# A change to a kernel

A Trainium2 kernel in Tile. Each change is traced through the code before it is run; then its result is given, and at the end why.

## The inputs

From the reference program:

~~~python
kernel_name = 'mk_pixart_resid_d2_seqx_r4_76b3ec'
~~~

The reference program's inputs, by name, type and shape:

~~~text
x: float32 [1, 2048, 256]
ctx_1024: float32 [1, 1601, 256]
condB_tau: float32 [1]
fside_BxS2_0: float32 [1, 1601]
condB_pt: float32 [1]
_lenS2: int32 [1]
L0_xcond_Wq: float32 [256, 256]
L0_xcond_bq: float32 [256]
L0_xcond_Wk: float32 [256, 256]
L0_xcond_bk: float32 [256]
L0_xcond_Wv: float32 [256, 256]
L0_xcond_bv: float32 [256]
L0_xcond_Wo: float32 [256, 256]
L0_xcond_bo: float32 [256]
L0_ffn_router_w: float32 [8, 256]
L0_ffn_router_b: float32 [8]
L0_ffn_expert_w: float32 [8, 256, 256]
L0_ffn_expert_b: float32 [8, 256]
L1_xcond_W_a: float32 [256, 256]
L1_xcond_W_c: float32 [256, 512]
L1_ffn_slot_init: float32 [64, 256]
L1_ffn_w1: float32 [512, 128]
L1_ffn_b1: float32 [128]
L1_ffn_w2: float32 [128, 64]
L1_ffn_b2: float32 [64]
L1_ffn_tau: float32 [1]
L1_ffn_Wih: float32 [768, 256]
L1_ffn_Whh: float32 [768, 256]
L1_ffn_bih: float32 [768]
L1_ffn_bhh: float32 [768]
L1_ffn_wq: float32 [256, 64]
L1_ffn_bq: float32 [64]
L1_ffn_wk: float32 [256, 64]
L1_ffn_bk: float32 [64]
L1_ffn_wv: float32 [256, 256]
L1_ffn_bv: float32 [256]
L1_ffn_ln_g: float32 [256]
L1_ffn_ln_b: float32 [256]
L1_ffn_wvp: float32 [256, 256]
L1_ffn_bvp: float32 [256]
L1_ffn_wo: float32 [256, 256]
L1_ffn_bo: float32 [256]
~~~

## The kernel

This version passes the check below. Parts that the changes do not touch are left out, as marked.

~~~python
from contextlib import ExitStack
import numpy as np
import concourse.bass as bass
import concourse.tile as tile
from concourse import mybir
from concourse.masks import make_identity
from concourse._compat import with_exitstack
F32 = mybir.dt.float32
F32R = mybir.dt.float32r
BF16 = mybir.dt.bfloat16
I32 = mybir.dt.int32
AF = mybir.ActivationFunctionType
ALU = mybir.AluOpType
AX = mybir.AxisListType
PSUM = bass.MemoryType.PSUM
P = 128
T = 2048
D = 256
S = 1601
NT = T // P
LB = 512
NLB = T // LB
TPB = LB // P
NS = (S + P - 1) // P
H = 16
E = D // H
HP = 32
NG = 4
NE = 8
NSLOT = 64
NW = 64
NK = NW + 1
EPS = 1e-5
HR, W = 64, 3
ROW_OFF, ROW_SHIFT = W * E, W * E + 2
NROW = 3 * E + 4
VW = E + 1
SP = 1608
CH = SP // 4
DP = 13
PADDED = -3e38
def srows(i):
    return min(P, S - i * P)
@with_exitstack
# ... lines 45 to 51 stand in the diff
        n = src.shape[0] // rows
        t = pool.tile([rows, n, cols], F32, name=name + "_sb", **kw)
        (engine or nc.sync).dma_start(t, src.rearrange("(c p) n -> p c n", p=rows))
        return t
    def load_rows(pool, name, rows=P, engine=None):
        t = pool.tile([rows, a[name].shape[0]], F32, name=name + "_b")
        (engine or nc.gpsimd).dma_start(t, a[name].partition_broadcast(rows))
        return t
    ident = keep.tile([P, P], F32, name="ident")
    make_identity(nc, ident)
# ... lines 62 to 76 stand in the diff
        mv, rstd = stats
        nc.vector.tensor_scalar(
            dst[:, i, :], src[:, i, :], mv[:rows, i, 0:1], rstd[:rows, i : i + 1],
            ALU.subtract, ALU.mult,
        )
    def layer_norm(src, dst, n, rows=P):
        stats = layer_norm_stats(src, n, rows)
        for i in range(n):
            layer_norm_apply(src, dst, i, stats, rows)
    def transpose_block(xn, dst, ps_pool, tag):
        for c in range(2):
            ps = ps_pool.tile([P, LB], F32, tag=tag, name="tr_ps")
            for t in range(TPB):
                nc.tensor.transpose(
                    ps[:, t * P : (t + 1) * P], xn[:, t, c * P : (c + 1) * P], ident
                )
            if c == 0:
                nc.vector.tensor_copy(dst[:, c, :], ps)
            else:
                nc.scalar.copy(dst[:, c, :], ps)
    xnT = keep.tile([P, 2, LB], F32, name="xnT")
    ew = keep.tile([P, 2, NE * D], F32, name="expert_wT_sb")
    rw = keep.tile([P, 2, NE], F32, name="router_wT_sb")
    rb = keep.tile([P, NE], F32, name="router_b_b")
    eb = keep.tile([NE, D], F32, name="eb")
    rev = keep.tile([P, 1, NE], F32, name="rev")
    gate_0 = keep.tile([P, TPB, NE], F32, name="gate_0")
    def load_experts():
        nc.sync.dma_start(ew, a["expert_wT"].rearrange("(c p) n -> p c n", p=P))
# ... lines 106 to 112 stand in the diff
        full = [P, TPB, NE]
        for t in range(TPB):
            for c in range(2):
                nc.tensor.matmul(
                    ps[:, t, :], xT[:, c, t * P : (t + 1) * P], rw[:, c, :],
                    start=c == 0, stop=c == 1,
                )
        lg = pool.tile(full, F32, name="r_lg")
        nc.vector.tensor_tensor(lg, ps, rb.unsqueeze(1).to_broadcast(full), ALU.add)
        mx = pool.tile([P, TPB, 1], F32, name="r_mx")
        nc.vector.tensor_reduce(mx, lg, AX.X, ALU.max)
        d = pool.tile(full, F32, name="r_d")
        nc.vector.tensor_tensor(d, lg, mx.to_broadcast(full), ALU.subtract)
# ... lines 126 to 132 left out
        at = pool.tile([P, TPB, 1], F32, name="r_at")
        nc.vector.tensor_reduce(at, d, AX.X, ALU.max)
        nc.vector.tensor_tensor(gate, d, at.to_broadcast(full), ALU.is_equal)
        nc.vector.tensor_tensor(gate, gate, w.to_broadcast(full), ALU.mult)
        yield
    with (
        tc.tile_pool(name="att", bufs=1) as att,
        tc.tile_pool(name="dram", bufs=1, space=bass.MemoryType.DRAM) as dram,
        tc.tile_pool(name="ps_s", bufs=2, space=PSUM) as ps_s,
        tc.tile_pool(name="ps_a", bufs=1, space=PSUM) as ps_a,
        tc.manual_schedule(),
    ):
        kt_all = att.tile([P, NG, 2, SP], F32R, name="kt")
        kt = [kt_all[:, g] for g in range(NG)]
        v = att.tile([P, NS, H * VW + HP - VW + 1], F32, name="v")
        nq = 3
        qt = [att.tile([P, 2, LB], F32R, name=f"qt{n}") for n in range(nq)]
        ql = [att.tile([P, 2, LB], F32R, name=f"ql{n}") for n in range(nq)]
        hi_lo = [att.tile([P, LB], F32R, name=f"q{w}") for w in ("hi", "lo")]
        kb_all = att.tile([P, NG, 2, SP], BF16, name="kb")
        kb = [kb_all[:, g] for g in range(NG)]
        qb = [att.tile([P, 2, LB], BF16, name=f"qb{n}") for n in range(2)]
        one_two = [att.tile([P, LB], BF16, name=f"qp{w}") for w in range(2)]
# ... lines 156 to 159 left out
        q_rows = [
            [
                [dram.tile([P * W, LB], t, name=f"q_rows{b}{n}{t == BF16:d}") for n in range(2)]
# ... lines 163 to 166 left out
        def store_rows(rows, at, t, span=slice(None)):
            dst = rows.rearrange("(p w) s -> p w s", w=W)[:, at, span]
            src = raw(t)[:, span].unsqueeze(1)
            nc.sync.dma_start(dst, src.to_broadcast([P, dst.shape[1], dst.shape[2]]))
        def head_rows(rows, g, h):
            n = 2 * E * W
            at = h * HR * W + (g % 2) * n
            return rows[at : at + n, :].rearrange("(l r) s -> r l s", l=2)
        def fetch_rows(dst, rows, g):
            for h in range(2):
                nc.sync.dma_start(
                    raw(dst[h * HR : h * HR + W * E]), head_rows(rows, g, h)
                )
        def two():
            return ps_s.tile([P, 2, LB], F32, tag="psc", name="s_ps")
        def small():
            return ps_a.tile([P, LB], F32, tag="pa1", name="a1_ps")
        def big():
            return ps_a.tile([P, 2, LB], F32, tag="pa2", name="a2_ps")
        def turn(ps, src, t, c, n=P):
            nc.tensor.transpose(ps[:, t * P : (t + 1) * P], src[:, t, c * P : c * P + n], ident)
        def largest(u, banks=(2, 1)):
# ... lines 189 to 191 left out
            def scores(n, i):
                if n == 0:
                    kept["mx"] = att.tile([P, 2, TPB, 4, 2], F32, name="mx", bufs=2)
                m = min(banks[i % 2], 64 - n)
                flat = kept["mx"].rearrange("p a t c h -> p (a t c h)")
                if banks[i % 2] == 1:
                    ps = small().unsqueeze(1)
                else:
                    ps = two() if i % 2 else big()
                for k in range(m):
                    h, c = (n + k) % 2, (n + k) // 2 % 4
                    t, pl = (n + k) // 8 % 4, (n + k) // 32
                    rows = slice(h * HR, h * HR + ROW_SHIFT)
                    nc.tensor.matmul(
                        ps[:, k, :CH], qb[u % 2][rows, pl, t * P : (t + 1) * P],
                        kb[g][rows, pl, c * CH : (c + 1) * CH], start=True, stop=True,
                    )
                nc.vector.tensor_reduce(flat[:, n : n + m], ps[:, :m, :CH], AX.X, ALU.max)
# ... lines 210 to 214 left out
            def least():
                mx = kept["mx"]
                neg = att.tile([P, 2, TPB, 2], F32, name="neg", bufs=2)
                nsp = kept["nsp"] = att.tile([P, TPB, 2, 2, 2], F32, name="nsp", bufs=2)
# ... lines 219 to 226 left out
            def turned():
                ps = small()
                nsp = kept["nsp"]
                nT = att.tile([8, LB], F32, name="nT")
                for t in range(TPB):
                    nc.tensor.transpose(
                        ps[:8, t * P : (t + 1) * P],
                        nsp[:, t].rearrange("p a h w -> p (a h w)"), ident,
                    )
                nc.scalar.copy(nT, ps[:8, :])
                for pl in range(2):
                    for h in range(2):
                        r = h * HR + ROW_SHIFT
                        nc.sync.dma_start(
                            raw(q[r : r + 2, pl, :]),
                            nT[(pl * 2 + h) * 2 : (pl * 2 + h) * 2 + 2, :],
                        )
            yield None, least
            yield None, turned
        def first_part(hi, ps, bias):
# ... lines 247 to 253 stand in the diff
            cols = att.tile([P, 7], F32, name="cols")
            d = proj.tile([P, DP], F32, name="d")
            def load_ctx(engine, half, c):
                s0, sn = half * 2 * CH, (2 * CH, S - 2 * CH)[half]
                engine.dma_start(ctxT[:, c, s0 : s0 + sn], ctxT_in[:, c, s0 : s0 + sn])
            def load_x(engine, lb):
                ts = slice(lb * TPB, (lb + 1) * TPB)
                engine.dma_start(x_sb[:, ts, :], x_in[:, ts, :])
            nc.scalar.dma_start(cols, a["cols"])
            wk = load(proj, "WkT_h", D)
            load_ctx(nc.scalar, 0, 1)
            load_ctx(nc.sync, 0, 0)
# ... lines 266 to 270 left out
            wv = load(proj, "WvT", D)
            bk, bq, bv = cols[:, 0:2], cols[:, 2:4], cols[:, 4:6]
            nc.gpsimd.memset(ctxT[:, :, S:], 0.0)
# ... lines 274 to 277 left out
            tau4 = proj.tile([P, 1], F32, name="tau4")
            nc.vector.tensor_scalar_mul(tau4, cols[:, 6:7], 0.25)
            nc.vector.tensor_scalar_mul(bk, bk, tau4)
            nc.vector.tensor_scalar_mul(wk, wk, tau4)
            pick = x_sb[:, 3 * TPB : 3 * TPB + 2, :].rearrange("p t d -> p (t d)")
            pick = pick.bitcast(BF16).rearrange("p (k l r) -> p k l r", k=4, l=2)
            nc.vector.memset(pick, 0.0)
            picked = pick.rearrange("p k l (h r) -> p k l h r", h=2)
            from_ident = ident.rearrange("p (h r) -> p h r", h=2)
            for k, ws in enumerate(((0, 1), (2,), (0, 2), (1,))):
                for w in ws:
                    for pl in range(2):
                        nc.vector.tensor_copy(
                            picked[:, k, pl, :, w : W * E : W],
                            from_ident[:, :, pl * E : (pl + 1) * E],
                        )
            pick_off = proj.tile([2, P], BF16, name="pick_off")
            nc.vector.memset(pick_off, 0.0)
            at_off = slice(ROW_OFF, ROW_OFF + 2)
            nc.vector.tensor_copy(
# ... lines 298 to 303 stand in the diff
            off_b = proj.tile([P, 2, DP], BF16, name="off_b")
            off_rows = [dram.tile([4, P * DP], F32, name="off_rows0"),
                        dram.tile([2, P * DP], BF16, name="off_rows1")]
            idle = ew.rearrange("p c n -> p (c n)")
            off_r = idle[:2, 2 * SP : 2 * SP + SP // 2].bitcast(BF16)
            def offsets():
                nc.vector.tensor_scalar_mul(d, d, 0.25)
                nc.vector.memset(raw(off_t), 1.0)
                for off in (off_b, off_t):
                    nc.vector.tensor_copy(off[:, 0, :], d)
                    nc.vector.tensor_tensor(off[:, 1, :], d, raw(off)[:, 0, :], ALU.subtract)
                for rows, off in zip(off_rows[::-1], (off_b, off_t)):
                    nc.sync.dma_start(rows.rearrange("w (p j) -> p w j", p=P), raw(off))
                nc.sync.dma_start(off_r, off_rows[1][:, :SP])
# ... lines 318 to 325 left out
            khi = proj.tile([P, SP], F32R, name="khi")
            klo = proj.tile([P, SP], F32R, name="klo")
            k1 = proj.tile([P, SP], BF16, name="k1")
            k2 = proj.tile([P, SP], BF16, name="k2")
            khi_of = khi, idle[:, 0:SP].bitcast(F32R)
            klo_of = klo, idle[:, SP : 2 * SP].bitcast(F32R)
            def keys(n, half, part, ps):
                s0 = (half * 2 + part) * CH
                for c in range(2):
                    nc.tensor.matmul(
                        ps[:, part, :CH], wk[:, c, n * P : (n + 1) * P],
                        ctxT[:, c, s0 : s0 + CH], start=c == 0, stop=c == 1,
                    )
            def pieces(t, half):
                return t[:, half * 2 * CH : (half + 1) * 2 * CH].rearrange(
                    "p (k s) -> p k s", k=2
                )
            def first_keys(n, half, ps, hi):
                first_part(pieces(hi, half), ps[:, :, :CH], bk[:, n : n + 1])
            def second_keys(n, half, ps, hi, lo):
                second_part(
                    pieces(lo, half), pieces(hi, half), ps[:, :, :CH], bk[:, n : n + 1]
                )
            def store_search_keys(n, span=slice(None)):
                store_rows(k_rows[n], slice(0, 2), k1, span)
                store_rows(k_rows[n], slice(2, 3), k2, span)
            def fetch_search_keys(g):
                fetch_rows(kb[g], k_rows[g // 2], g)
            def spread(g):
                hi, lo = khi_of[g // 2], klo_of[g // 2]
                for w, t in ((1, hi), (2, hi), (0, lo)):
                    for h in range(2):
                        for pl in range(2):
                            f = h * HR + (2 * (g % 2) + pl) * E
                            nc.sync.dma_start(
# ... lines 361 to 381 stand in the diff
                def stats():
                    rstd_of.append(layer_norm_stats(xb, TPB))
                yield stats
                for half in range(2):
                    def norm(half=half):
                        for t in range(half * 2, half * 2 + 2):
                            layer_norm_apply(xb, xn, t, rstd_of[0])
                    yield norm
                for c in range(2):
                    def turned(c=c):
                        ps = small()
                        for t in range(TPB):
                            turn(ps, xn, t, c)
                        nc.scalar.copy(xnT[:, c, :], ps)
                    yield turned
                for n in range(2):
                    def project(n=n):
                        ps = small()
                        for c in range(2):
                            nc.tensor.matmul(
                                ps, wq[:, c, n * P : (n + 1) * P], xnT[:, c, :],
# ... lines 403 to 410 stand in the diff
                        for t in (one_two, hi_lo):
                            second_part(t[1], t[0], ps, b)
                        store_queries(lb, n)
                    yield project
            def store_queries(lb, n):
                search, rows = q_rows[1][lb % 2][n], q_rows[0][lb % 2][n]
                store_rows(search, slice(0, W, 2), one_two[0])
# ... lines 418 to 423 stand in the diff
                    s0 = (half * 2 + part) * CH
                    for k, t in enumerate((k1, k2)):
                        nc.tensor.matmul(
                            ps[:, part, :CH], pick[:, k, pl, :], t[:, s0 : s0 + CH],
                            start=k == 0, stop=False,
                        )
                    nc.tensor.matmul(
                        ps[:, part, :CH], pick_off, off_r[:, s0 : s0 + CH],
                        start=False, stop=True,
                    )
                dst = pieces(kb[0][:, pl, :], half)
                if scalar:
                    nc.scalar.copy(dst, ps[:, :, :CH])
                else:
                    nc.vector.tensor_copy(dst, ps[:, :, :CH])
            kept_q = []
            def pick_queries(ps, b):
                first_part(one_two[0], ps, b)
                second_part(one_two[1], one_two[0], ps, b)
                kept_q.append((ps, b))
                pick_keys(1, 0, True)
                to = big()
                for pl in range(2):
                    for k in range(2):
                        nc.tensor.matmul(
                            to[:, pl, :], pick[:, 2 + k, pl, :], one_two[k],
                            start=k == 0, stop=k == 1,
                        )
                nc.scalar.activation(qb[0][:, 0, :], to[:, 0, :], AF.Identity, bias=ones)
                nc.vector.tensor_scalar_add(qb[0][:, 1, :], to[:, 1, :], ones)
            def residual(lb):
                for t in range(lb * TPB, (lb + 1) * TPB):
                    nc.gpsimd.tensor_tensor(x_sb[:, t, :], x_sb[:, t, :], bo, ALU.add)
# ... lines 457 to 459 left out
            def fill(u):
# ... lines 461 to 463 left out
                for h in range(2):
                    src = head_rows(rows, g, h).rearrange("(e w) l s -> e w l s", w=W)
                    nc.sync.dma_start(
                        raw(ql[u % nq][h * HR : h * HR + W * E : W]), src[:, W - 1]
# ... lines 468 to 472 left out
            ps_of = [two() for _ in range(2)]
            for part in range(2):
                keys(0, 0, part, ps_of[0])
            first_keys(0, 0, ps_of[0], k1)
            second_keys(0, 0, ps_of[0], k1, k2)
            for part in range(2):
                keys(0, 1, part, ps_of[1])
            first[1]()
            first[2]()
            first_keys(0, 1, ps_of[1], k1)
            second_keys(0, 1, ps_of[1], k1, k2)
            store_search_keys(0)
            first[3]()
            first[4]()
            pick_keys(0, 0, False)
            first_keys(0, 0, ps_of[0], khi)
            second_keys(0, 0, ps_of[0], khi, klo)
            first[5]()
# ... lines 491 to 500 stand in the diff
                fetch_offsets(off_rows[0], kt_all, 0, 1)
                fetch_offsets(off_rows[1], kb_all, 1, NG)
                fill_search(1)
                fetch_search_keys(1)
                fill(1)
                spread(1)
                fetch_offsets(off_rows[0], kt_all, 1, NG)
# ... lines 508 to 532 stand in the diff
                for g in (2, 3):
# ... lines 534 to 544 stand in the diff
            fill_search(2)
            load_x(nc.sync, 1)
        with (
            tc.tile_pool(name="att2", bufs=2) as att2,
            tc.tile_pool(name="esp", bufs=5) as esp,
            tc.tile_pool(name="ps_o", bufs=1, space=PSUM) as ps_o,
        ):
            nat_of = {}
            wo = load(att2, "WoT", D, bufs=1)
            bo = att2.tile([P, D], F32, name="bo", bufs=1)
            nc.sync.dma_start(bo, a["bo"].partition_broadcast(P))
            def bias():
                bvr = att2.tile([P, 2, P], F32, tag="osb", name="bvr")
                for c in range(2):
                    nc.vector.tensor_copy(bvr[:, c, :], bv[:, c : c + 1].to_broadcast([P, P]))
                ps = small()
# ... lines 561 to 568 left out
            LEAD, PER, NSL = 6, 22, 2 * NS
# ... lines 570 to 573 left out
            def finish(u, acc):
                lb, g = divmod(u, NG)
                osb = att2.tile([P, TPB, P], F32, name="osb")
                nc.scalar.copy(osb.rearrange("p t q -> p (t q)"), acc)
                if g == 0:
                    nat_of[lb] = att2.tile([P, TPB, D], F32, name="nat", bufs=1)
                nat = nat_of[lb]
                def rows():
                    ps = small()
# ... lines 583 to 586 left out
                    nc.vector.reciprocal(rec, ps[:, :, :, E : E + 1])
                    nc.vector.tensor_tensor(
                        nat[:, :, g * NG * E : (g + 1) * NG * E].rearrange(
                            "p t (j r) -> p t j r", r=E
                        ),
                        ps[:, :, :, 0:E], rec.to_broadcast([P, TPB, NG, E]), ALU.mult,
# ... lines 593 to 596 left out
                aT = att2.tile([P, 2, LB], F32, name="aT", bufs=1)
                for c in range(2):
                    def turned(c=c):
                        ps = small()
                        for t in range(TPB):
                            turn(ps, nat, t, c)
                        nc.scalar.copy(aT[:, c, :], ps)
                    yield turned
                for half in range(2):
                    def out_half(half=half):
                        ps = small().rearrange("p (t d) -> p t d", t=2)
                        for tt in range(2):
                            t = half * 2 + tt
# ... lines 610 to 614 left out
                        xs = x_sb[:, lb * TPB + half * 2 : lb * TPB + half * 2 + 2, :]
                        nc.vector.tensor_tensor(xs, xs, ps, ALU.add)
                    yield out_half
            def block_0():
                steps = list(block(0))[:5]
                routed = []
                def begin():
                    ps = small()[:, : TPB * NE].rearrange("p (t e) -> p t e", e=NE)
                    routed.append(route(xnT, ps, att2, gate_0))
                    next(routed[0])
                return steps + [begin, lambda: next(routed[0])]
            def weigh(u, i, acc, es):
                n = srows(i)
                for j in range(NG):
                    h = (u % NG) * NG + j
                    nc.tensor.matmul(
                        acc[HP * j : HP * (j + 1), :], v[:n, i, h * VW : h * VW + HP],
                        es[j // 2][:n, j % 2, :], start=i == 0, stop=i == NS - 1,
                    )
                if i == NS - 1:
# ... lines 635 to 637 left out
            for u in range(NU):
                acc = None
                for i in range(NS):
                    if (u, i) == (0, 1):
                        later.append(bias)
# ... lines 643 to 648 left out
                    if u % NG == 0 and i == 2 and u // NG + 1 < NLB:
                        later.extend(block(u // NG + 1))
                        later.append(lambda lb=u // NG + 1: residual(lb))
                    n = srows(i)
                    es = []
                    for pl in range(2):
                        slot = (u * NS + i) * 2 + pl
                        one = two_banks = None
                        ready = later and slot >= free
                        if done < due(slot) and ahead and not (ready and done + 1 > due(slot)):
# ... lines 659 to 665 left out
                        if pl == 0 and two_banks:
                            two_banks()
                        ps = two()
                        for k, q in enumerate((qt, ql)):
                            for h in range(2):
                                rows = slice(h * HR, h * HR + NROW)
                                nc.tensor.matmul(
                                    ps[:n, h, :], kt[u % NG][rows, pl, i * P : i * P + n],
                                    q[u % nq][rows, pl, :], start=k == 0, stop=k == 1,
                                )
                        e = esp.tile([P, 2, LB], F32, name="es")
                        nc.scalar.activation(e[:n], ps[:n], AF.Exp)
                        es.append(e)
                        if pl == 1:
# ... lines 680 to 686 left out
                            shift.pop(0)()
                        elif ready and (not two_banks or slot > free or len(later) > 6):
                            later.pop(0)()
                            free = slot + (2 if len(later) > 3 else 3)
                    if i == 0:
                        acc = ps_o.tile([P, LB], F32, tag="po", name="acc")
                    before = (u, i, acc, es)
                if u + nq < NU:
                    assert u % NG != 1 or len(later) < 2, (u, len(later))
                    fill(u + nq)
                    fill_search(u + nq)
            weigh(*before)
            while later:
# ... lines 700 to 705 stand in the diff
    si_pool = ctx.enter_context(tc.tile_pool(name="ps_si", bufs=1, space=PSUM))
    ctx.enter_context(tc.manual_schedule())
    def bank(shape, name):
        return ps_pool.tile(shape, F32, tag="ps", name=name)
    ctx_sb = late.tile([P, NS, D], F32, name="ctx_sb")
    nfull = S // P
    nc.sync.dma_start(
        ctx_sb[:, :nfull, :], a["ctx"][: nfull * P, :].rearrange("(i p) d -> p i d", p=P)
    )
    nc.sync.dma_start(ctx_sb[: S - nfull * P, nfull, :], a["ctx"][nfull * P :, :])
    wa = load(late, "W_aT", D)
    wc = load(late, "W_cT", D)
    sT = load(late, "slotT", NSLOT)
# ... lines 719 to 723 left out
    wsk = load(late, "wk", D // 4)
    wsv = load(late, "wv", D)
    wvp = load(late, "wvp", D)
    wout = load(late, "wo", D)
    slen_i = late.tile([P, 1], I32, name="slen_i")
# ... lines 729 to 735 left out
    nc.gpsimd.dma_start(s_nat, a["slot"])
# ... lines 737 to 748 left out
    def normed(lb, xn, xT):
        xb = x_sb[:, lb * TPB : (lb + 1) * TPB, :]
        stats = layer_norm_stats(xb, TPB)
        yield
        for t in range(TPB):
            layer_norm_apply(xb, xn, t, stats)
        yield
        for c in range(2):
            ps = bank([P, LB], "tr_ps")
            for t in range(TPB):
                nc.tensor.transpose(
                    ps[:, t * P : (t + 1) * P], xn[:, t, c * P : (c + 1) * P], ident
                )
            nc.scalar.copy(xT[:, c, :], ps)
            yield
    turned_of, gate_of = {0: xnT}, {0: gate_0}
    def turned_gate(lb):
        gate = gate_of[lb]
        ps = bank([NE, LB], "g_ps")
        for t in range(TPB):
            nc.tensor.transpose(ps[:, t * P : (t + 1) * P], gate[:, t, :], ident)
        gT = moe.tile([NE, LB], F32, name="gT")
        nc.scalar.copy(gT, ps)
        return gT
    def front(lb):
        xn = moe.tile([P, TPB, D], F32, name="xn2")
        xT = moe.tile([P, 2, LB], F32, name="xT2")
        yield from normed(lb, xn, xT)
        turned_of[lb] = xT
        ps = bank([P, TPB, NE], "r_ps")
        gate_of[lb] = moe.tile([P, TPB, NE], F32, name="r_gate")
        yield from route(xT, ps, moe, gate_of[lb])
    def experts(lb):
        xT, gate = turned_of[lb], gate_of[lb]
        xb = x_sb[:, lb * TPB : (lb + 1) * TPB, :]
        gT = None
        for t in range(TPB):
            tok = slice(t * P, (t + 1) * P)
            for pair in range(NE // 2):
# ... lines 788 to 803 left out
            if t % 2:
                ps = y_pool.tile([P, 2, D], F32, tag="y", name="eb_ps")
                for k in range(2):
                    tok = slice((t - 1 + k) * P, (t + k) * P)
# ... lines 808 to 811 left out
    def window():
# ... lines 813 to 816 left out
        hi = late.tile([P, 1], F32, name="hi")
        nc.vector.tensor_scalar(hi, pt, 16.0, slen, ALU.add, ALU.min)
# ... lines 819 to 821 left out
        base_i = late.tile([P, 1], I32, name="base_i")
        nc.vector.tensor_copy(base_i, base)
        nc.vector.tensor_copy(base, base_i)
        at_i = late.tile([NW, 1], I32, name="at_i")
        nc.gpsimd.iota(at_i, pattern=[[0, 1]], base=0, channel_multiplier=1)
        at = late.tile([NW, 1], F32, name="at")
        nc.vector.tensor_copy(at, at_i)
        nc.vector.tensor_tensor(at, at, base[:NW, :], ALU.add)
        nc.vector.tensor_copy(at_i, at)
        ew_w = late.tile([NW, D], F32, name="ew_w")
        nc.gpsimd.indirect_dma_start(
            ew_w, None, a["ctx"], bass.IndirectOffsetOnAxis(ap=at_i, axis=0)
        )
        yield
        def in_window(pos, n, name):
            t = late.tile([P, n], F32, name=name)
            nc.vector.tensor_scalar(t, pos, lo, None, ALU.is_ge)
            nc.vector.scalar_tensor_tensor(t, pos, hi, t, ALU.is_le, ALU.mult)
# ... lines 840 to 846 left out
        posr_i = late.tile([P, NW], I32, name="posr_i")
# ... lines 848 to 860 left out
        row_i = late.tile([P, NS], I32, name="row_i")
        nc.gpsimd.iota(row_i, pattern=[[P, NS]], base=0, channel_multiplier=1)
        row = late.tile([P, NS], F32, name="row")
        nc.vector.tensor_copy(row, row_i)
        ins = in_window(row, NS, "ins")
        gs = gauss(row, NS, "gs")
# ... lines 867 to 873 left out
        ps = bank([P, 2, NW], "eT_ps")
        for c in range(2):
            nc.tensor.transpose(ps[:, c, :], ew_w[:, c * P : (c + 1) * P], ident[:NW, :NW])
# ... lines 877 to 880 left out
        ps = bank([1, D], "out_ps")
        for i in range(NS):
            n = srows(i)
            nc.tensor.matmul(
                ps, gs[:n, i : i + 1], ctx_sb[:n, i, :], start=i == 0, stop=i == NS - 1
# ... lines 886 to 889 left out
        ps = bank([P, 2], "oT_ps")
# ... lines 891 to 897 left out
        ps = bank([P, 2, NW], "m_ps")
# ... lines 899 to 908 left out
        ps = bank([NK, D], "ew_ps")
# ... lines 910 to 915 left out
    def windowed(lb):
        xb = x_sb[:, lb * TPB : (lb + 1) * TPB, :]
        full = [P, TPB, NK]
        xn = moe.tile([P, TPB, D], F32, name="xn3")
        xT = moe.tile([P, 2, LB], F32, name="xT3")
        yield from normed(lb, xn, xT)
        m, neg, nout, evw = ready["window"]
        ps = bank(full, "s3_ps")
# ... lines 924 to 942 left out
        ps = bank([NK, LB], "t3_ps")
        for t in range(TPB):
            nc.tensor.transpose(ps[:, t * P : (t + 1) * P], sc[:, t, :], ident)
        scT = moe.tile([NK, LB], F32, name="scT")
        nc.scalar.copy(scT, ps)
        yield
        for half in range(2):
            ps = bank([P, 2, D], "o3_ps")
            for tt in range(2):
                tok = slice((half * 2 + tt) * P, (half * 2 + tt + 1) * P)
# ... lines 953 to 960 left out
            xs = xb[:, half * 2 : half * 2 + 2, :]
            nc.gpsimd.tensor_tensor(xs, xs, th, ALU.add)
            yield
    xn4 = slot.tile([P, NT, D + 1], F32, name="xn4")
    nc.gpsimd.memset(xn4[:, :, D : D + 1], 1.0)
    aT = slot.tile([NSLOT + 1, T], F32, name="aT4")
    psi = si_pool.tile([NSLOT, D + 1], F32, name="si_ps")
    hidden = {}
    def slots():
        smT = slot.tile([P, 2, 1], F32, name="smT")
# ... lines 971 to 976 left out
        ps = bank([P, 1], "b1_ps")
# ... lines 978 to 981 left out
        brz = slot.tile([NSLOT, 2 * D], F32, name="brz")
        nc.vector.tensor_tensor(brz, bih[:, 0 : 2 * D], bhh[:, 0 : 2 * D], ALU.add)
        ps = bank([NSLOT, 2 * D], "rz_ps")
# ... lines 985 to 990 left out
        hn = slot.tile([NSLOT, D], F32, name="hn")
        ps = bank([NSLOT, D], "hn_ps")
# ... lines 993 to 999 left out
    def weights(lb):
        tl = slice(lb * TPB, (lb + 1) * TPB)
        full = [P, TPB, NSLOT]
        xb = xn4[:, tl, 0:D]
        xT = moe.tile([P, 2, LB], F32, name="xT4")
        yield from normed(lb, xb, xT)
        ps = bank([P, LB], "h_ps")
        for c in range(2):
            nc.tensor.matmul(ps, w1[:, c, :], xT[:, c, :], start=c == 0, stop=c == 1)
        hT = moe.tile([P, LB], F32, name="hT")
        nc.scalar.activation(hT, ps, AF.Gelu, bias=b1)
        yield
        ps = bank(full, "l_ps")
# ... lines 1013 to 1021 left out
        rest = moe.tile(full, F32, name="rest")
        for t in range(TPB):
            nc.vector.max(mx8[:, t, :], lg[:, t, :])
            nc.vector.match_replace(rest[:, t, :], mx8[:, t, :], lg[:, t, :], -3e38)
        yield
        nc.vector.tensor_tensor(rest, rest, lg, ALU.not_equal)
# ... lines 1028 to 1032 left out
        nc.vector.tensor_tensor(lg, lg, rest, ALU.mult)
# ... lines 1034 to 1043 left out
        ps = bank([NSLOT + 1, LB], "at_ps")
        for t in range(TPB):
            nc.tensor.transpose(ps[:, t * P : (t + 1) * P], alpha[:, t, :], ident)
        nc.scalar.copy(aT[:, lb * LB : (lb + 1) * LB], ps)
# ... lines 1048 to 1059 left out
    for lb in range(NLB):
        beside = [front(lb + 1) if lb + 1 < NLB else None]
        if lb == 0:
            beside += [after(window(), slots())]
        else:
            beside += [windowed(lb - 1), weights(lb - 2) if lb > 1 else None]
        beside = in_turn(*beside)
        for n, _ in enumerate(experts(lb)):
            for _ in range(1 if n % 2 == 0 else 2):
                next(beside, None)
        for _ in beside:
            pass
    for _ in in_turn(windowed(NLB - 1), weights(NLB - 2)):
        pass
    for _ in weights(NLB - 1):
        pass
# ... lines 1076 to 1082 stand in the diff
        for c in range(2):
            nc.tensor.transpose(
                ps[:, c, :], src[:, c * P : (c + 1) * P], ident[:NSLOT, :NSLOT]
            )
        t = slot.tile([P, 2, NSLOT], F32, name=name)
        nc.vector.tensor_copy(t, ps)
        return t
    siT = turned(si, "siT")
    brz, hn = hidden["gates"]
    psz = bank([NSLOT, 2 * D], "rz_ps")
    psn = bank([NSLOT, D], "in_ps")
    for ps, span in ((psz, slice(0, 2 * D)), (psn, slice(2 * D, 3 * D))):
        for c in range(2):
            nc.tensor.matmul(
                ps, siT[:, c, :], wih[:, c, span], start=c == 0, stop=c == 1
            )
# ... lines 1099 to 1105 stand in the diff
    nc.scalar.activation(hn, hn, AF.Tanh)
    sn = slot.tile([NSLOT, D], F32, name="sn")
    nc.vector.tensor_tensor(sn, s_nat, hn, ALU.subtract)
    nc.vector.tensor_tensor(sn, sn, rz[:, D : 2 * D], ALU.mult)
    nc.vector.tensor_tensor(sn, sn, hn, ALU.add)
    snT = turned(sn, "snT")
    qk = []
    for wt, b, name in ((wsq, bsq, "q4"), (wsk, bsk, "k4")):
        ps = bank([NSLOT, NSLOT], name + "_ps")
        for c in range(2):
            nc.tensor.matmul(ps, wt[:, c, :], snT[:, c, :], start=c == 0, stop=c == 1)
        t = slot.tile([NSLOT, NSLOT], F32, name=name)
        nc.vector.tensor_scalar_add(t, ps, b)
        qk.append(t)
# ... lines 1120 to 1122 left out
    v4 = slot.tile([NSLOT, D], F32, name="v4")
    nc.vector.tensor_tensor(v4, psv, bsv, ALU.add)
    ps = bank([NSLOT, NSLOT], "qk_ps")
    nc.tensor.matmul(ps, qk[0], qk[1], start=True, stop=True)
    nmx = slot.tile([NSLOT, 1], F32, name="nmx4")
    nc.vector.tensor_reduce(nmx, ps, AX.X, ALU.max, negate=True)
    scale = float((D // 4) ** -0.5)
    nc.vector.tensor_scalar_mul(nmx, nmx, scale)
    pa = slot.tile([NSLOT, NSLOT], F32, name="pa4")
    ssum = slot.tile([NSLOT, 1], F32, name="ssum")
    nc.scalar.activation(pa, ps, AF.Exp, bias=nmx, scale=scale, accum_out=ssum)
    nc.vector.reciprocal(ssum, ssum)
    nc.vector.tensor_scalar_mul(pa, pa, ssum)
    ps = bank([NSLOT, NSLOT], "pt_ps")
    nc.tensor.transpose(ps, pa, ident[:NSLOT, :NSLOT])
    paT = slot.tile([NSLOT, NSLOT], F32, name="paT")
    nc.vector.tensor_copy(paT, ps)
    ps = bank([NSLOT, D], "sc_ps")
    nc.tensor.matmul(ps, paT, v4, start=True, stop=True)
    y = slot.tile([NSLOT, 1, D], F32, name="y4")
# ... lines 1143 to 1148 left out
    ps = bank([NSLOT, D], "sv_ps")
    for c in range(2):
        nc.tensor.matmul(ps, yT[:, c, :], wvp[:, c, :], start=c == 0, stop=c == 1)
    sv = slot.tile([NSLOT, D], F32, name="sv")
    nc.vector.tensor_tensor(sv, ps, bvp, ALU.add)
    svT = turned(sv, "svT")
    ps = bank([NSLOT, D], "s2_ps")
# ... lines 1156 to 1159 left out
    for t2 in range(NT // 2):
        ps = bank([P, 2, D], "f_ps")
# ... lines 1162 to 1166 left out
        o = moe.tile([P, 2, D], F32, name="o", bufs=3)
        tl = slice(t2 * 2, t2 * 2 + 2)
        nc.vector.tensor_tensor(o, x_sb[:, tl, :], ps, ALU.add)
        nc.sync.dma_start(o_out[:, tl, :], o)
def lay_out(i):
    c = np.ascontiguousarray
    def heads(wT):
        n = wT.shape[0]
        return wT.reshape(n, 2, 4, 2, E).transpose(0, 1, 3, 2, 4).reshape(n, D)
# ... lines 1176 to 1183 left out
    got = {
        "x": i["x"][0],
        "ctx": i["ctx_1024"][0],
        "ctxT": i["ctx_1024"][0].T,
# ... lines 1188 to 1198 left out
        "expert_wT": i["L0_ffn_expert_w"].transpose(2, 0, 1).reshape(D, NE * D),
# ... lines 1200 to 1202 left out
        "slot": i[f + "slot_init"],
# ... lines 1204 to 1215 left out
        "wk": i[f + "wk"],
        "bsk": i[f + "bk"][:, None],
        "wv": i[f + "wv"],
# ... lines 1219 to 1242 left out
~~~

## The check

Each version is built for the chip and then run in the instruction-level simulator with its race detector on. The run must end, and the outputs must be finite and agree with the reference within bounds. A version can fail by a data race, a semaphore race, a deadlock, NaN or inf, wrong values, a read of memory that it has not written, or a refusal by the build. The simulator fills memory that was never written with NaN and refuses most reads of bytes that still belong to an earlier tile. Tile gives a tile its slot at its first write; tiles of one tag take their slots in the order in which the code first writes them, while other ready work may be reordered; a deadlock over slots is found when the kernel is built. The race detector takes semaphore waits and drains, with what follows from them, as order. Queue order serves between TensorE's matmuls and transposes, except in the row-tile case below; on another engine it does not order a compute instruction's write after an earlier compute instruction's read, whatever the distance. It also counts as data races, when nothing orders them, two engines on one PSUM bank and 32-partition quadrant, reads included; two matmuls from different row tiles of one tiling mode into one bank and quadrant; and two Pool instructions in which different Q7 cores both read or both write the same 16 partitions, the cores being counted from each operand's start partition. A wait on an engine's compute instruction covers its earlier compute instructions. Most reads of SBUF or PSUM bytes last written under another tensor's name are refused, padding included.

## Change 1, to the kernel above

~~~diff
--- before.py
+++ after.py
@@ -45,7 +45,7 @@
 def body(ctx: ExitStack, tc: tile.TileContext, a: dict, out: bass.AP):
     nc = tc.nc
     keep = ctx.enter_context(tc.tile_pool(name="keep", bufs=1))
-    work = ctx.enter_context(tc.tile_pool(name="work", bufs=4))
+    work = [ctx.enter_context(tc.tile_pool(name="work", bufs=1))]
     x_sb = keep.tile([P, NT, D], F32, name="x_sb")
     def load(pool, name, cols, engine=None, rows=P, **kw):
         src = a[name]
@@ -62,15 +62,15 @@
     mhalf = keep.tile([P, 4], F32, name="mhalf")
     nc.gpsimd.memset(mhalf, -0.5)
     def layer_norm_stats(src, n, rows=P):
-        stats = work.tile([P, 4, 6], F32, name="ln_stats")
-        mv = work.tile([P, 4, 2], F32, name="ln_mv")
+        stats = work[0].tile([P, 4, 6], F32, name="ln_stats")
+        mv = work[0].tile([P, 4, 2], F32, name="ln_mv")
         for i in range(n):
             nc.vector.bn_stats(stats[:rows, i, :], src[:, i, :])
         for i in range(n):
             nc.vector.bn_aggr(mv[:rows, i, :], stats[:rows, i, :])
-        ve = work.tile([P, 4], F32, name="ln_ve")
+        ve = work[0].tile([P, 4], F32, name="ln_ve")
         nc.vector.tensor_scalar_add(ve[:rows, :n], mv[:rows, :n, 1], EPS)
-        rstd = work.tile([P, 4], F32, name="ln_rstd")
+        rstd = work[0].tile([P, 4], F32, name="ln_rstd")
         nc.gpsimd.tensor_tensor(rstd[:rows, :n], ve[:rows, :n], mhalf[:rows, :n], ALU.pow)
         return mv, rstd
     def layer_norm_apply(src, dst, i, stats, rows=P):
@@ -106,7 +106,7 @@
         nc.sync.dma_start(rw, a["router_wT"].rearrange("(c p) n -> p c n", p=P))
         nc.sync.dma_start(rb, a["router_b"].partition_broadcast(P))
         nc.sync.dma_start(eb, a["expert_b"])
-        rev_i = work.tile([P, 1, NE], I32, name="rev_i", bufs=1)
+        rev_i = work[0].tile([P, 1, NE], I32, name="rev_i", bufs=1)
         nc.gpsimd.iota(rev_i, pattern=[[0, 1], [-1, NE]], base=NE, channel_multiplier=0)
         nc.vector.tensor_copy(rev, rev_i)
     def route(xT, ps, pool, gate):
@@ -247,7 +247,10 @@
             nc.scalar.activation(hi, ps, AF.Identity, bias=bias)
         def second_part(lo, hi, ps, bias):
             nc.vector.scalar_tensor_tensor(lo, ps, bias, raw(hi), ALU.add, ALU.subtract)
-        with tc.tile_pool(name="proj", bufs=1) as proj:
+        with (
+            tc.tile_pool(name="proj", bufs=1) as proj,
+            tc.tile_pool(name="ps_x", bufs=1, space=PSUM) as ps_x,
+        ):
             ctxT = proj.tile([P, 2, SP], F32, name="ctxT")
             ctxT_in = a["ctxT"].rearrange("(c p) s -> p c s", p=P)
             x_in = a["x"].rearrange("(t p) d -> p t d", p=P)
@@ -298,6 +301,13 @@
                 pick_off.rearrange("p (h r) -> p h r", h=2)[:, :, at_off],
                 ident[:2, :2].unsqueeze(1).to_broadcast([2, 2, 2]),
             )
+            units = x_sb[:, 3 * TPB + 2, :]
+            less_f = proj.tile([P, P], F32R, name="less_f")
+            less_b = units[:, 0 : P // 2].bitcast(BF16)
+            more_b = units[:, P // 2 : P].bitcast(BF16)
+            nc.vector.tensor_scalar_mul(less_f, ident, -1.0)
+            nc.vector.tensor_scalar_mul(less_b, ident, -1.0)
+            nc.vector.tensor_copy(more_b, ident)
             ones = proj.tile([P, 1], F32, name="ones")
             nc.vector.tensor_reduce(ones, from_ident[:, :, at_off], AX.XY, ALU.add)
             off_t = proj.tile([P, 4, DP], F32R, name="off_t")
@@ -361,21 +371,18 @@
                                 raw(kt[g][h * HR + w : h * HR + W * E : W, pl, :]),
                                 raw(t[f : f + E, :]),
                             )
-            def values(i0, i1):
-                ps = two()
-                for i in range(i0, i1):
-                    n = srows(i)
-                    for c in range(2):
-                        nc.tensor.matmul(
-                            ps[:n, i - i0, :D], ctxT[:, c, i * P : i * P + n], wv[:, c, :],
-                            start=c == 0, stop=c == 1,
-                        )
-                for i in range(i0, i1):
-                    n = srows(i)
-                    nc.scalar.copy(
-                        v[:n, i, : H * VW].rearrange("p (h r) -> p h r", r=VW)[:, :, :E],
-                        ps[:n, i - i0, :D].rearrange("p (h r) -> p h r", r=E),
-                    )
+            def values(i):
+                ps = single()
+                n = srows(i)
+                for c in range(2):
+                    nc.tensor.matmul(
+                        ps[:n, :D], ctxT[:, c, i * P : i * P + n], wv[:, c, :],
+                        start=c == 0, stop=c == 1,
+                    )
+                nc.scalar.copy(
+                    v[:n, i, : H * VW].rearrange("p (h r) -> p h r", r=VW)[:, :, :E],
+                    ps[:n, :D].rearrange("p (h r) -> p h r", r=E),
+                )
             def block(lb):
                 xb = x_sb[:, lb * TPB : (lb + 1) * TPB, :]
                 rstd_of = []
@@ -403,8 +410,8 @@
                                 start=c == 0, stop=c == 1,
                             )
                         b = bq[:, n : n + 1]
-                        if lb == 0 and n == 0:
-                            pick_queries(ps, b)
+                        if lb == 0:
+                            (all_parts if n else pick_queries)(ps, b)
                             return
                         for t in (one_two, hi_lo):
                             first_part(t[0], ps, b)
@@ -418,6 +425,34 @@
                 store_rows(search, slice(1, 2), one_two[1])
                 store_rows(rows, slice(0, 2), hi_lo[0])
                 store_rows(rows, slice(2, 3), hi_lo[1])
+            def take(ps, weights, part, stop=True):
+                nc.tensor.matmul(
+                    ps, weights, part, start=False, stop=stop, skip_group_check=True
+                )
+            def all_parts(ps, b):
+                for t in (one_two, hi_lo):
+                    first_part(t[0], ps, b)
+                take(ps, less_b, one_two[0])
+                first_part(one_two[1], ps, b)
+                take(ps, more_b, one_two[0], False)
+                take(ps, less_f, hi_lo[0])
+                first_part(hi_lo[1], ps, b)
+                store_queries(0, 1)
+            turns = []
+            def single():
+                turns.append(0)
+                if len(turns) % 2:
+                    return ps_x.tile([P, LB], F32, tag="px", name="x_ps")
+                return small()
+            def pick_piece(c, pl):
+                ps = single()[:, :CH]
+                s0 = c * CH
+                for k, t in enumerate((k1, k2)):
+                    nc.tensor.matmul(
+                        ps, pick[:, k, pl, :], t[:, s0 : s0 + CH], start=k == 0, stop=False
+                    )
+                nc.tensor.matmul(ps, pick_off, off_r[:, s0 : s0 + CH], start=False, stop=True)
+                nc.scalar.copy(kb[0][:, pl, s0 : s0 + CH], ps)
             def pick_keys(half, pl, scalar):
                 ps = big()
                 for part in range(2):
@@ -491,10 +526,14 @@
             def rest_of_first():
                 first_part(hi_lo[0], *kept_q[0])
                 first_keys(0, 1, ps_of[1], khi)
+                take(kept_q[0][0], less_f, hi_lo[0])
+                first_part(hi_lo[1], *kept_q[0])
+                store_queries(0, 0)
             def seconds_of_first():
-                second_part(hi_lo[1], hi_lo[0], *kept_q[0])
-                store_queries(0, 0)
-                second_keys(0, 1, ps_of[1], khi, klo)
+                for part in range(2):
+                    s0 = (2 + part) * CH
+                    take(ps_of[1][:, part, :CH], less_f, khi[:, s0 : s0 + CH])
+                first_keys(0, 1, ps_of[1], klo)
                 spread(0)
             def fetch_first():
                 fill(0)
@@ -508,25 +547,29 @@
             rest = [
                 rest_of_first,
                 seconds_of_first,
-                lambda: pick_keys(0, 1, True),
-                lambda: pick_keys(1, 1, True),
+                *(lambda c=c: pick_piece(c, 1) for c in range(4)),
                 fetch_first,
                 first[6],
             ]
-            def other_keys(half):
-                ps_of[half] = two()
-                keys(1, half, 0, ps_of[half])
-            def more_keys(half):
-                keys(1, half, 1, ps_of[half])
+            kept_k = {}
+            def other_keys(c):
+                ps = kept_k[c] = single()[:, :CH]
+                s0 = c * CH
+                for k in range(2):
+                    nc.tensor.matmul(
+                        ps, wk[:, k, P : 2 * P], ctxT[:, k, s0 : s0 + CH],
+                        start=k == 0, stop=k == 1,
+                    )
+                at, b = slice(s0, s0 + CH), bk[:, 1:2]
                 for hi in (k1, khi_of[1]):
-                    first_keys(1, half, ps_of[half], hi)
-            for half in range(2):
-                rest += [
-                    lambda h=half: other_keys(h),
-                    lambda h=half: more_keys(h),
-                    lambda h=half: second_keys(1, h, ps_of[h], k1, k2),
-                    lambda h=half: second_keys(1, h, ps_of[h], khi_of[1], klo_of[1]),
-                ]
+                    first_part(hi[:, at], ps, b)
+                second_part(klo_of[1][:, at], khi_of[1][:, at], ps, b)
+            def other_parts(c):
+                ps, b, at = kept_k[c], bk[:, 1:2], slice(c * CH, (c + 1) * CH)
+                take(ps, less_b, k1[:, at])
+                first_part(k2[:, at], ps, b)
+            for c in range(4):
+                rest += [lambda c=c: other_keys(c), lambda c=c: other_parts(c)]
             def spread_others():
                 store_search_keys(1)
                 fill(2)
@@ -534,11 +577,11 @@
                     spread(g)
                     fetch_search_keys(g)
             rest.append(spread_others)
-            rest += [lambda i=i: values(i, min(i + 2, NS)) for i in range(0, NS, 2)]
+            rest += [lambda i=i: values(i) for i in range(NS)]
             steps = list(largest(0, (2, 2)))
             for n, (_, step) in enumerate(steps):
                 step()
-                if n % 3 and rest:
+                if rest:
                     rest.pop(0)()
             for step in rest:
                 step()
@@ -700,6 +743,7 @@
                 later.pop(0)()
     late = ctx.enter_context(tc.tile_pool(name="late", bufs=1))
     moe = ctx.enter_context(tc.tile_pool(name="moe", bufs=2))
+    work[0] = ctx.enter_context(tc.tile_pool(name="work4", bufs=4))
     slot = ctx.enter_context(tc.tile_pool(name="slot", bufs=1))
     y_pool = ctx.enter_context(tc.tile_pool(name="ps_y", bufs=3, space=PSUM))
     ps_pool = ctx.enter_context(tc.tile_pool(name="ps", bufs=4, space=PSUM))
@@ -1076,7 +1120,7 @@
     den = slot.tile([NSLOT, 1], F32, name="den")
     nc.vector.tensor_scalar_add(den, psi[:, D : D + 1], 1e-8)
     nc.vector.reciprocal(den, den)
-    si = slot.tile([NSLOT, D], F32, name="si")
+    si = slot.tile([NSLOT, D], F32, tag="si", name="si")
     nc.vector.tensor_scalar_mul(si, psi[:, 0:D], den)
     def turned(src, name):
         ps = bank([P, 2, NSLOT], name + "_ps")
@@ -1099,7 +1143,7 @@
     rz = slot.tile([NSLOT, 2 * D], F32, name="rz")
     nc.vector.tensor_tensor(rz, brz, psz, ALU.add)
     nc.scalar.activation(rz, rz, AF.Sigmoid)
-    bn = slot.tile([NSLOT, D], F32, name="bn")
+    bn = slot.tile([NSLOT, D], F32, tag="si", name="bn")
     nc.vector.tensor_tensor(bn, psn, bih[:, 2 * D : 3 * D], ALU.add)
     nc.vector.tensor_tensor(hn, hn, rz[:, 0:D], ALU.mult)
     nc.vector.tensor_tensor(hn, hn, bn, ALU.add)
~~~

### Trace

1. Hunks in order.
 - `work` becomes a one-entry list over a `bufs=1` pool. `ln_stats`, `ln_mv`, `ln_ve`, `ln_rstd` and `rev_i` come from `work[0]`.
 - A PSUM pool `ps_x` of one bank is opened beside `proj`.
 - `less_f` (F32R, 512 B), `less_b` and `more_b` (BF16 views of `x_sb` row 14) are added.
 - `values` takes one block and one bank instead of two.
 - `project` at lb 0 calls `pick_queries` (n=0) or `all_parts` (n=1).
 - `take`, `all_parts`, `single` and `pick_piece` are new.
 - `rest_of_first` and `seconds_of_first` subtract the high part on TensorE.
 - The n=1 keys go in four pieces, and `rest` pops at every step.
 - `work[0]` becomes `work4` (`bufs=4`) in the late phase.
 - `si` and `bn` share the tag `si`.

2. PSUM space. `ps_s` takes 2 x 2 = 4 banks, `pa1` 1, `pa2` 2 and `ps_x` 1, so 8 of 8. `ps_x` closes with `proj`, before `ps_o` opens its one bank. The peak is 8 and fits.

3. SBUF space. One set of the four layer-norm tiles is 96 + 32 + 32 + 32 = 192 B, with padding to 32. Going from four to one frees 576 B; `less_f` adds 512 B, so the projection phase shrinks by 64 B. The late phase gains 192 B (one old set beside four new ones) and loses 1024 B by the shared tag. Neither peak grows.

4. Can one slot for `rstd` block a layer norm? In the attention phase each block's steps are `stats`, `norm`, `norm`, and `later` is a FIFO. Block 1's `stats` is queued after block 0's applies, which are direct calls (`first[1]()`, `first[2]()`), and block 2's therefore comes after block 1's applies. `block_0` only builds a list; its bodies run when popped. In the late phase `front`, `windowed` and `weights` interleave, but `work[0]` is read at call time and is then `work4`, with the same four slots as before.

5. New constants. `units` is `x_sb[:, 14, :]`. `less_b` takes floats 0 to 63, which are 128 bf16 elements, and `more_b` floats 64 to 127. `pick` holds rows 12 and 13, so nothing overlaps. All three are fully written from `ident`, [P, P], before any `take`. Could the load of rows 12 to 15 destroy them? `pick` needs the same load to be late. The only printed load near the end is `load_x(nc.sync, 1)`, rows 4 to 7, after every `rest` step. The load for block 3 is in unprinted lines; as a tracked write to `x_sb`, it waits for reads issued earlier.

6. Operands of `take`. `less_b` pairs with BF16 `one_two[0]` or `k1`; `less_f` pairs with F32R `hi_lo[0]` or `khi`. Both sides are in SBUF with K = 128, and N is 512 or 402, inside one bank. `less_f` is written as an F32R tile by the vector engine.

7. Do the accumulations land on set bits? The Trainium skill's PSUM page says a matmul without `first_mm` adds where the bit is set, and only TensorE changes bits.
 - `kept_q` sits in `pa1`; its two `project` matmuls cover 512 columns. Before `rest_of_first` come `pick_keys` and `to = big()`, in `pa2`, and score step 0, also `big()`. No clear reaches `pa1`.
 - `ps_of[1]` has two banks, each opened by `keys(0, 1, part, ...)` over `:CH`. Its takes cover the same columns.
 - `other_keys(c)` opens its bank, and `other_parts(c)` adds to the same range.
 Every `take` adds.

8. Arithmetic. `first_part` gives hi = round(ps + b). After `take`, PSUM holds ps - hi, and the next `first_part` gives round(ps - hi + b), the old `second_part`. In `all_parts`, `one_two[0]` and `hi_lo[0]` are both taken before any subtraction. `less_b` gives ps - o, then `more_b` restores ps to about one fp32 rounding. `less_f` then gives ps - hi. In `other_keys`, `khi` and `klo` are made from unaltered ps, and only then does `other_parts` subtract `k1`. The order is right in each. Multiplying an already rounded part by -1 and zeros loses nothing; all parts are finite, the pad columns of `ctxT` being memset to 0.

9. Group flags. The first `take` ends with stop before the read. In `all_parts` the add-back has `stop=False`, but the `less_f` take follows with stop before the `hi_lo[1]` read. Each such call carries `skip_group_check=True`.

10. Slot order by hand. `largest(0, (2, 2))` has 32 score steps of m = 2: even i uses `big()`, odd i `two()`.
 - i=0: `pa2`; then `rest_of_first` ends `kept_q`.
 - i=1: the `two()` slot of `ps_of[0]`, whose last read precedes; then `seconds_of_first` ends `ps_of[1]`.
 - i=2: `pa2`, then `pick_piece(0)`, turn 1, `px`.
 - i=3: a `two()` slot, that of `ps_of[1]` or of step 1, the last reads of both preceding; then piece 1 in `pa1`, free after `kept_q`.
 - Pieces 2 and 3 use `px` and `pa1`. Then come `fetch_first` and `first[6]` in `pa1`, finished within the step.
 - `other_keys(0)` is turn 5 in `px`; `other_parts(0)` follows. `other_keys(1)` is turn 6 in `pa1`.

11. Might `turned` in `largest`, which calls `small()`, fall between `other_keys(1)` and `other_parts(1)` and wait for ever? `rest` has 2 + 4 + 1 + 1 + 8 + 1 + 13 = 30 entries and drains by step 29. `least` and `turned` come after the 32 scores. Lines 210 to 214 are unseen, but the key parts end at step 15, well inside the score steps. No held tile meets a second first write.

12. Readers of moved data. Scores use plane 1 of `kb[0]` from n = 32, step 16; the pieces write it after steps 2 to 5, columns 0, 402, 804 and 1206, up to 1608. Plane 0 comes from `pick_keys(0, 0)` and `pick_keys(1, 0)`. The pieces read n = 0 `k1`, before `other_keys(0)` rewrites it. `store_queries(0, 0)` runs once, before `fill(0)`; `store_queries(0, 1)` runs in `first[6]`, before `fill(2)`. `store_search_keys(1)` follows `other_parts(3)`, so `k2` is complete. `spread(0)` still follows both halves of `klo`.

13. Bank conflicts. In `other_keys` ScalarE reads twice, VectorE reads once using `khi`, and TensorE later writes. All touch one tile, and same-bank pairs of two engines are serialized by the framework. Pieces mix K = 128 and K = 2 in one bank, which are not two row tiles of one tiling mode. `values(12)` writes and copies 65 rows only, a matching range. The first `acc` write may reuse the `ps_x` bank, as a pool released and tracked, and its `start=i == 0` clears each quadrant.

14. Shared tag `si`. `si` is last read by `turned(si, "siT")`, traced before `bn` is written. `bn` is read only by the add into `hn`. No printed line reads `si` afterwards, so the single slot passes on cleanly.

15. Weighing. No fault was found. The riskiest new access is `take(kept_q[0][0], less_f, hi_lo[0])`, an add into a bank held across several steps. It is closed by `largest(0, (2, 2))`, which keeps scores out of `pa1`, and by `rest_of_first` being the first entry popped. Remaining doubt lies in unprinted uses of `x_sb` row 14 and in the builder's view of the mixed-dtype group. The forecast is a pass.

Verdict before the run: it passes the check (chance of passing: 82 in 100).

### Result

The version passed the check. It also gave the right result on a Trainium2 chip.

## Why change 1 passed

A near version deadlocked:

~~~text
DeadlockException: Deadlock detected!
Tile ln_mv_8118 (needed by I-8123, InstBNStatsAggregate from kernel.py::70) is waiting for a slot of tag 'ln_mv' (without tag= or offset=, a tile's tag is its name) of pool 'work' (bufs=2); all of that tag's slots are held by ln_mv_8082, ln_mv_8103.
If the tiles on a line above must be live at the same time, raise bufs= for their tag or give some of them another tag.
  line 1282, in kernel: with tile.TileContext(nc) as tc:
~~~

From that version to this one (the hunks that bear on the fault; 3 others are left out):

~~~diff
--- before.py
+++ after.py
@@ -46,5 +46,5 @@
     nc = tc.nc
     keep = ctx.enter_context(tc.tile_pool(name="keep", bufs=1))
-    work = ctx.enter_context(tc.tile_pool(name="work", bufs=2))
+    work = [ctx.enter_context(tc.tile_pool(name="work", bufs=1))]
     x_sb = keep.tile([P, NT, D], F32, name="x_sb")
     def load(pool, name, cols, engine=None, rows=P, **kw):
@@ -63,13 +63,13 @@
     nc.gpsimd.memset(mhalf, -0.5)
     def layer_norm_stats(src, n, rows=P):
-        stats = work.tile([P, 4, 6], F32, name="ln_stats")
-        mv = work.tile([P, 4, 2], F32, name="ln_mv")
+        stats = work[0].tile([P, 4, 6], F32, name="ln_stats")
+        mv = work[0].tile([P, 4, 2], F32, name="ln_mv")
         for i in range(n):
             nc.vector.bn_stats(stats[:rows, i, :], src[:, i, :])
         for i in range(n):
             nc.vector.bn_aggr(mv[:rows, i, :], stats[:rows, i, :])
-        ve = work.tile([P, 4], F32, name="ln_ve")
+        ve = work[0].tile([P, 4], F32, name="ln_ve")
         nc.vector.tensor_scalar_add(ve[:rows, :n], mv[:rows, :n, 1], EPS)
-        rstd = work.tile([P, 4], F32, name="ln_rstd")
+        rstd = work[0].tile([P, 4], F32, name="ln_rstd")
         nc.gpsimd.tensor_tensor(rstd[:rows, :n], ve[:rows, :n], mhalf[:rows, :n], ALU.pow)
         return mv, rstd
@@ -744,4 +744,5 @@
     late = ctx.enter_context(tc.tile_pool(name="late", bufs=1))
     moe = ctx.enter_context(tc.tile_pool(name="moe", bufs=2))
+    work[0] = ctx.enter_context(tc.tile_pool(name="work4", bufs=4))
     slot = ctx.enter_context(tc.tile_pool(name="slot", bufs=1))
     y_pool = ctx.enter_context(tc.tile_pool(name="ps_y", bufs=3, space=PSUM))
~~~

The place most easily broken is the life of `mv` and `rstd` across a `yield`. `normed` calls `layer_norm_stats`, yields, and only then issues the `layer_norm_apply` reads that free both tiles. In the late loop, at lb = 2, `beside` joins `front(3)`, `windowed(1)` and `weights(0)`, each running `normed`, so three `ln_mv` tiles can be live under `manual_schedule`.

The near version served that phase from `work` with `bufs=2`. Its message shows the rule: `ln_mv_8118` has no slot, because `ln_mv_8082` and `ln_mv_8103` hold both. The three generators are the likely owners; the message does not name them. `ln_stats` is not the blocked tag, since its last reader, `bn_aggr`, is issued before the yield.

This version sets `work[0]` to the `work4` pool with `bufs=4` before the late loop. `layer_norm_stats` looks up `work[0]` when called, so late calls take the four-slot pool: three live sets fit. The first pool can have `bufs=1`, because `block` pushes `stats`, `norm`, `norm` in order into a list popped from the front, so one set is finished before the next begins. The original kernel was protected by `bufs=4` throughout.

The trace in hindsight. The forecast was right. Step 4 decided it: one set at a time in the attention phase, and `work[0]` "read at call time". It stopped at "the same four slots as before" and never counted the live sets, which are at most three, at lb = 2; the body of `in_turn` is not printed. Steps 5 and 11 rested partly on left-out lines, for the load of the last `x_sb` rows and for lines 210 to 214. The pass settles for the checker, and the right result on the chip settles for that run, the doubts about row 14 and about the group mixing `less_b`, `more_b` and `less_f`.

To carry over. When a change cuts `bufs` of a pool used by a helper whose tiles are read after a `yield`, count per phase how many generators can stand between the write and the last read. Then check which pool the helper looks up in that phase.
